# Cross-attention kernel: context split shared between ScalarE and GpSimd, finer waits in the score products, and VectorE's step order with layer norm and mask preparation spread over two steps

A Trainium2 kernel in raw Bass, reviewed for correctness before it was run.

## The reference

~~~python
import numpy as np
import jax
import jax.numpy as jnp
def _softmax(x, axis=-1):
    return jax.nn.softmax(x, axis=axis)
def _gelu(x):
    return jax.nn.gelu(x, approximate=True)
def _silu(x):
    return jax.nn.silu(x)
def _sigmoid(x):
    return jax.nn.sigmoid(x)
def _layernorm(x, axis=-1, eps=1e-05):
    m = jnp.mean(x, axis=axis, keepdims=True)
    v = jnp.var(x, axis=axis, keepdims=True)
    return (x - m) / jnp.sqrt(v + eps)
def _scatter_add(tgt, idx, src, axis=0):
    return tgt.at[idx].add(src)
def _segment_sum(src, seg, n):
    return jax.ops.segment_sum(src, seg, n)
kernel_name = 'mk_xattn_seq_d1_seqx_r4_bcb896'
def setup_inputs(seed: int=0):
    np.random.seed(seed)
    _w = jnp.asarray
    def _rec_inputs():
        import jax
        import jax.numpy as jnp
        _rk = jax.random.key(seed)
        x = -0.0009896 + 1 * jax.random.normal(jax.random.fold_in(_rk, 1), (8, 256, 256), jnp.float32)
        _lenS = 256 - jax.random.randint(jax.random.fold_in(_rk, 7), (8,), 0, max(1, 256 // 4) + 1, jnp.int32)
        _lenS2 = 256 - jax.random.randint(jax.random.fold_in(_rk, 8), (8,), 0, max(1, 256 // 4) + 1, jnp.int32)
        _ctx_768P = jax.random.normal(jax.random.fold_in(_rk, 11), (8, 16, 192), jnp.float32)
        _ctx_768c = jax.random.dirichlet(jax.random.fold_in(_rk, 511), 0.3 * jnp.ones((16,), jnp.float32), (8, 256))
        _ctx_768t = jnp.einsum('bsk,bkd->bsd', _ctx_768c, _ctx_768P)
        _ctx_768t = _ctx_768t * jax.lax.rsqrt(jnp.mean(jnp.square(_ctx_768t)) + 1e-12) * 0.953939
        ctx_768 = 0.00095986 + 0.999812 * (_ctx_768t + 0.3 * jax.random.normal(jax.random.fold_in(_rk, 611), (8, 256, 192), jnp.float32))
        _validS = jnp.arange(256)[None, :] < _lenS[:, None]
        _validS2 = jnp.arange(256)[None, :] < _lenS2[:, None]
        _causal = jnp.tril(jnp.ones((256, 256), dtype=bool))
        mask_BxS2_if1 = jnp.where(jnp.ones((8, 256), dtype=bool), 1, 0).astype(jnp.int32)
        return (x, ctx_768, mask_BxS2_if1)
    x, ctx_768, mask_BxS2_if1 = _rec_inputs()
    def _L0_xattn_setup():
        import jax, jax.numpy as jnp
        import numpy as np
        import math
        H = 8
        D = 256
        D_I = 256
        D_L = 192
        EPS = 1e-05
        key = jax.random.key(seed)
        ks = jax.random.split(key, 8)
        B, NQ, NK = (8, 196, 128)
        img_embed = jax.random.normal(ks[0], (B, NQ, D_I), dtype=jnp.float32)
        sent_embed = jax.random.normal(ks[1], (B, NK, D_L), dtype=jnp.float32)
        atten_mask = jnp.ones((B, NK), dtype=jnp.int32)
        Wq = jax.random.normal(ks[2], (D_I, H * D), dtype=jnp.float32) * (1.0 / math.sqrt(D_I))
        Wk = jax.random.normal(ks[3], (D_L, H * D), dtype=jnp.float32) * (1.0 / math.sqrt(D_L))
        Wv = jax.random.normal(ks[4], (D_L, H * D), dtype=jnp.float32) * (1.0 / math.sqrt(D_L))
        Wo = jax.random.normal(ks[5], (H * D, D_I), dtype=jnp.float32) * (1.0 / math.sqrt(H * D))
        gamma = jnp.ones((D_I,), dtype=jnp.float32)
        beta = jnp.zeros((D_I,), dtype=jnp.float32)
        return {'img_embed': img_embed, 'sent_embed': sent_embed, 'atten_mask': atten_mask, 'Wq': Wq, 'Wk': Wk, 'Wv': Wv, 'Wo': Wo, 'gamma': gamma, 'beta': beta}
    _L0_xattn_all = _L0_xattn_setup()
    _L0_xattn_in = {k: v for k, v in _L0_xattn_all.items() if k in ('Wq', 'Wk', 'Wv', 'Wo', 'gamma', 'beta')}
    del _L0_xattn_all
    return {'x': x, 'ctx_768': ctx_768, 'mask_BxS2_if1': mask_BxS2_if1, 'L0_xattn_Wq': _L0_xattn_in['Wq'], 'L0_xattn_Wk': _L0_xattn_in['Wk'], 'L0_xattn_Wv': _L0_xattn_in['Wv'], 'L0_xattn_Wo': _L0_xattn_in['Wo'], 'L0_xattn_gamma': _L0_xattn_in['gamma'], 'L0_xattn_beta': _L0_xattn_in['beta']}
def reference(x, ctx_768, mask_BxS2_if1, L0_xattn_Wq, L0_xattn_Wk, L0_xattn_Wv, L0_xattn_Wo, L0_xattn_gamma, L0_xattn_beta):
    import jax
    import jax.numpy as jnp
    def _L0_xattn_ref(img_embed, sent_embed, atten_mask, Wq, Wk, Wv, Wo, gamma, beta):
        import jax, jax.numpy as jnp
        import numpy as np
        import math
        H = 8
        D = 256
        D_I = 256
        D_L = 192
        EPS = 1e-05
        B = img_embed.shape[0]
        Q = (img_embed @ Wq).reshape(B, -1, H, D).transpose(0, 2, 1, 3)
        K = (sent_embed @ Wk).reshape(B, -1, H, D).transpose(0, 2, 1, 3)
        V = (sent_embed @ Wv).reshape(B, -1, H, D).transpose(0, 2, 1, 3)
        score = jnp.einsum('bhqd,bhkd->bhqk', Q, K) / math.sqrt(D)
        mask = (atten_mask != 0)[:, None, None, :]
        score = jnp.where(mask, score, -jnp.inf)
        attn = jax.nn.softmax(score, axis=-1)
        ctx = jnp.einsum('bhqk,bhkd->bqhd', attn, V).reshape(B, -1, H * D)
        out = ctx @ Wo + img_embed
        mu = jnp.mean(out, axis=-1, keepdims=True)
        var = jnp.var(out, axis=-1, keepdims=True)
        return (out - mu) * jax.lax.rsqrt(var + EPS) * gamma + beta
    x = _L0_xattn_ref(x, ctx_768, mask_BxS2_if1, L0_xattn_Wq, L0_xattn_Wk, L0_xattn_Wv, L0_xattn_Wo, L0_xattn_gamma, L0_xattn_beta)
    return x
_drawn_inputs = setup_inputs
def setup_inputs(seed=0):
    import zlib
    import numpy as np
    out = dict(_drawn_inputs(seed))
    spreads = {'L0_xattn_gamma': (1.0, 0.2), 'L0_xattn_beta': (0.0, 0.1)}
    factors = {}
    for name, (base, spread) in spreads.items():
        noise = np.random.default_rng([zlib.crc32(name.encode()), seed]).standard_normal(out[name].shape)
        drawn = base * np.exp(spread * noise) if base else spread * noise
        out[name] = jnp.asarray(drawn.astype(out[name].dtype))
    for name, factor in factors.items():
        out[name] = (out[name] * factor).astype(out[name].dtype)
    return out
~~~

## The kernel before

This version passed the check below.

~~~python
from contextlib import ExitStack
import numpy as np
import concourse.bass as bass
from concourse import mybir
F32 = mybir.dt.float32
F32R = mybir.dt.float32r
I32 = mybir.dt.int32
ALU = mybir.AluOpType
ACT = mybir.ActivationFunctionType
P = 128
B = 8
S = 256
KV = 256
H = 8
D = 256
DI = 256
DL = 192
EPS = 1e-5
SCALE = 1.0 / D ** 0.5
UP = DL - P
PAIRS = H // 2
STEPS = B * PAIRS
QT = S // P
KT = KV // P
IT = DI // P
DT = D // P
PW = 2 * P + 2 * UP
MASKED = -3.0e38
LAG = 2
SQ = 32
SQUARES = KV // SQ
ROWS = P // SQ
def attention_kernel(nc, xT, x, ctxT, ctx, mask, wqT, wkT, wvT, wo, gamma, beta, out, scratch):
    es = ExitStack()
    with es:
        def sb(name, shape, dt=F32):
            return es.enter_context(nc.sbuf_tensor(name, shape, dt))
        def bank(name, shape):
            return es.enter_context(nc.psum_tensor(name, shape, F32))
        def sem(name):
            return es.enter_context(nc.semaphore(name))
        wq_raw = sb("wq_raw", [P, H * DT, DI])
        wk_raw = sb("wk_raw", [P, H * DT, DL])
        wv_raw = sb("wv_raw", [P, H * DT, DL])
        wo_raw = sb("wo_raw", [P, H * DT, DI])
        A_hi = sb("A_hi", [P, IT, PAIRS * PW], F32R)
        A_lo = sb("A_lo", [P, IT, PAIRS * PW], F32R)
        CL_hi = sb("CL_hi", [P, H, DI], F32R)
        CL_lo = sb("CL_lo", [P, H, DI], F32R)
        CU_hi = sb("CU_hi", [P, PAIRS, DI], F32R)
        CU_lo = sb("CU_lo", [P, PAIRS, DI], F32R)
        gamma_sb = sb("gamma_sb", [P, DI])
        beta_sb = sb("beta_sb", [P, DI])
        ident = sb("ident", [P, P])
        eps_col = sb("eps_col", [P, QT])
        power_col = sb("power_col", [P, QT])
        xT_raw = sb("xT_raw", [P, IT, S])
        xT_hi = sb("xT_hi", [P, IT, S], F32R)
        xT_lo = sb("xT_lo", [P, IT, S], F32R)
        ctxT_raw = sb("ctxT_raw", [P, 2, KV])
        ctxT_hi = sb("ctxT_hi", [P, 2, KV], F32R)
        ctxT_lo = sb("ctxT_lo", [P, 2, KV], F32R)
        ctx_raw = sb("ctx_raw", [P, KT, DL])
        ctxL_hi = sb("ctxL_hi", [P, KT, P], F32R)
        ctxL_lo = sb("ctxL_lo", [P, KT, P], F32R)
        ctxU = sb("ctxU", [P, KT, 3 * UP], F32R)
        mask_raw = sb("mask_raw", [P, KV], I32)
        mask_low = sb("mask_low", [P, KV])
        mask_bias = sb("mask_bias", [P, KV])
        x_res = sb("x_res", [P, QT, DI])
        gL_hi = sb("gL_hi", [P, 2, S], F32R)
        gL_lo = sb("gL_lo", [P, 2, S], F32R)
        gU = sb("gU", [P, 2, S], F32R)
        neg_scores = sb("neg_scores", [P, 2 * QT, KV])
        neg_max = sb("neg_max", [P, 2 * QT])
        probs = [sb(f"probs{n}", [P, 2 * QT, KV]) for n in range(2)]
        row_sum = sb("row_sum", [P, 2 * QT])
        inv_sum = sb("inv_sum", [P, 2 * QT])
        squares = sb("squares", [P, SQUARES, 2 * QT, SQ])
        pT_raw = [sb(f"pT_raw{n}", [P, KT, ROWS, 2 * QT, SQ]) for n in range(2)]
        pT_hi = sb("pT_hi", [P, KT, 2, S], F32R)
        pT_lo = sb("pT_lo", [P, KT, 2, S], F32R)
        tL_hi = sb("tL_hi", [P, 2, S], F32R)
        tL_lo = sb("tL_lo", [P, 2, S], F32R)
        tU_small = sb("tU_small", [P, S])
        tU = sb("tU", [P, S])
        tU_hi = sb("tU_hi", [P, S], F32R)
        tU_lo = sb("tU_lo", [P, S], F32R)
        y = sb("y", [P, QT, DI])
        y_scaled = sb("y_scaled", [P, QT, DI])
        y_out = sb("y_out", [P, QT, DI])
        stats = sb("stats", [P, QT, 6])
        mean_var = sb("mean_var", [P, QT, 2])
        var_eps = sb("var_eps", [P, QT])
        rstd = sb("rstd", [P, QT])
        score_bank = [bank("score_bank0", [P, QT, KV]), bank("score_bank1", [P, QT, KV])]
        tL_bank = bank("tL_bank", [P, 2, S])
        tU_bank = bank("tU_bank", [P, 2, S])
        gL_bank = bank("gL_bank", [P, 2, S])
        gU_bank = bank("gU_bank", [P, 2, S])
        out_bank = bank("out_bank", [P, QT, DI])
        spare_bank = bank("spare_bank", [P, 2, S])
        fold_banks = [spare_bank, out_bank, tL_bank, tU_bank]
        pT_banks = {STEPS - 2: [gL_bank, gU_bank], STEPS - 1: score_bank}
        q_head_in = [sem(f"q_head_in{h}") for h in range(2)]
        q_weights_in = [sem(f"q_weights_in{j}") for j in range(PAIRS)]
        o_weights_in = [sem(f"o_weights_in{j}") for j in range(PAIRS)]
        affine_in = sem("affine_in")
        xT_in = sem("xT_in")
        ctxT_in = sem("ctxT_in")
        ctx_in = sem("ctx_in")
        mask_in = sem("mask_in")
        x_res_in = sem("x_res_in")
        out_stored = sem("out_stored")
        constants = sem("constants")
        A_product = sem("A_product")
        A_hi_done = sem("A_hi_done")
        A_split = sem("A_split")
        C_product = sem("C_product")
        C_hi_done = sem("C_hi_done")
        C_split = sem("C_split")
        xT_hi_done = sem("xT_hi_done")
        xT_split = sem("xT_split")
        ctxT_hi_done = sem("ctxT_hi_done")
        ctxT_split = sem("ctxT_split")
        ctx_hi_done = sem("ctx_hi_done")
        ctx_split = sem("ctx_split")
        mask_lowered = sem("mask_lowered")
        mask_ready = sem("mask_ready")
        g_product = sem("g_product")
        g_hi_done = sem("g_hi_done")
        g_split = sem("g_split")
        scores_done = sem("scores_done")
        max_done = sem("max_done")
        exp_done = sem("exp_done")
        inv_done = sem("inv_done")
        probs_done = sem("probs_done")
        squares_done = sem("squares_done")
        squares_stored = sem("squares_stored")
        pT_in = [sem(f"pT_in{n}") for n in range(2)]
        pT_done = sem("pT_done")
        pT_hi_done = sem("pT_hi_done")
        pT_split = sem("pT_split")
        t_product = sem("t_product")
        t_hi_done = sem("t_hi_done")
        tU_small_done = sem("tU_small_done")
        tU_summed = sem("tU_summed")
        t_split = sem("t_split")
        out_product = sem("out_product")
        out_bank_read = sem("out_bank_read")
        stats_done = sem("stats_done")
        mean_done = sem("mean_done")
        var_eps_done = sem("var_eps_done")
        rstd_done = sem("rstd_done")
        y_scaled_done = sem("y_scaled_done")
        y_out_done = sem("y_out_done")
        waits_passed = sem("waits_passed")
        pool_waits_passed = sem("pool_waits_passed")
        block = es.enter_context(nc.Block())
        def batch_of(src, b):
            if isinstance(b, int):
                return src[b]
            return src[bass.ds(b, 1)].rearrange("o p a c -> p (o a) c")
        @block.sync
        def _(sp):
            def load_xT(b):
                sp.dma_start(xT_raw[:], batch_of(xT, b)).then_inc(xT_in, 16)
            def load_ctxT(b):
                sp.dma_start(ctxT_raw[:], batch_of(ctxT, b)).then_inc(ctxT_in, 16)
            def load_ctx(b):
                sp.dma_start(ctx_raw[:], batch_of(ctx, b)).then_inc(ctx_in, 16)
            def load_x_res(b):
                sp.dma_start(x_res[:], batch_of(x, b)).then_inc(x_res_in, 16)
            def load_mask(b):
                src = mask[b:b + 1] if isinstance(b, int) else mask[bass.ds(b, 1)]
                sp.dma_start(mask_raw[:], src.broadcast_to((P, KV))).then_inc(mask_in, 16)
            def store_out(b):
                sp.wait_ge(y_out_done, QT * b + QT)
                sp.dma_start(batch_of(out, b), y_out[:]).then_inc(out_stored, 16)
            sp.sem_inc(out_stored, 16)
            for j in range(PAIRS):
                if j > 0:
                    tiles = slice(2 * j * DT, 2 * (j + 1) * DT)
                    sp.dma_start(wk_raw[:, tiles], wkT[:, tiles]).then_inc(q_weights_in[j], 16)
                    sp.dma_start(wq_raw[:, tiles], wqT[:, tiles]).then_inc(q_weights_in[j], 16)
                else:
                    for h in range(2):
                        tiles = slice(h * DT, (h + 1) * DT)
                        sp.dma_start(wk_raw[:, tiles], wkT[:, tiles]).then_inc(q_head_in[h], 16)
                    load_xT(0)
            load_ctxT(0)
            load_mask(0)
            load_ctx(0)
            for j in range(PAIRS):
                tiles = slice(2 * j * DT, 2 * (j + 1) * DT)
                sp.dma_start(wv_raw[:, tiles], wvT[:, tiles]).then_inc(o_weights_in[j], 16)
                sp.dma_start(wo_raw[:, tiles], wo[:, tiles]).then_inc(o_weights_in[j], 16)
            load_x_res(0)
            sp.dma_start(gamma_sb[:], gamma.broadcast_to((P, DI))).then_inc(affine_in, 16)
            sp.dma_start(beta_sb[:], beta.broadcast_to((P, DI))).then_inc(affine_in, 16)
            def load_ahead(b):
                sp.wait_ge(xT_split, b)
                load_xT(b)
                sp.wait_ge(ctxT_split, b)
                load_ctxT(b)
                sp.wait_ge(mask_lowered, b)
                load_mask(b)
            def load_ctx_ahead(b):
                sp.wait_ge(ctx_split, 2 * b)
                load_ctx(b)
            def load_residual(b):
                sp.wait_ge(out_bank_read, b + 1)
                load_x_res(b)
            def carry_squares(t, j, raw_free=True):
                sp.wait_ge(squares_done, 2 * QT * t + 2 * QT)
                sp.dma_start(scratch[j].rearrange("i c k jj r -> (i c) (k jj r)"),
                             squares[:].rearrange("p s n r -> p (s n r)")).then_inc(squares_stored, 16)
                sp.wait_ge(squares_stored, 16 * t + 16)
                if raw_free:
                    sp.wait_ge(pT_split, 2 * (t - 2) + 2)
                for jj in range(ROWS):
                    sp.dma_start(pT_raw[j % 2][SQ * jj:SQ * (jj + 1)].rearrange("c k i n r -> c k i (n r)"),
                                 scratch[j][:, :, :, jj, :].rearrange("i c k r -> c k i r")).then_inc(pT_in[j % 2], 16)
            load_ahead(1)
            carry_squares(0, 0, raw_free=False)
            load_ctx_ahead(1)
            carry_squares(1, 1, raw_free=False)
            for t in range(2, PAIRS + 1):
                carry_squares(t, t % PAIRS)
            with sp.Fori(1, B - 1) as b:
                load_ahead(b + 1)
                carry_squares(PAIRS * b + 1, 1)
                load_ctx_ahead(b + 1)
                load_residual(b)
                carry_squares(PAIRS * b + 2, 2)
                store_out(b - 1)
                carry_squares(PAIRS * b + 3, 3)
                carry_squares(PAIRS * b + 4, 0)
            carry_squares(STEPS - 3, 1)
            load_residual(B - 1)
            store_out(B - 2)
            store_out(B - 1)
            sp.wait_ge(out_stored, 16 * B + 16)
        @block.tensor
        def _(pe):
            def split_products(into, pairs, first=True, last=True, shared=False):
                for n, (stationary, moving) in enumerate(pairs):
                    ins = nc.tensor.matmul(into, stationary, moving, start=first and n == 0,
                                           stop=last and n == len(pairs) - 1, skip_group_check=shared)
                return ins
            def fold_A(h):
                if h < 2:
                    pe.wait_ge(q_head_in[h], 32)
                elif h % 2 == 0:
                    pe.wait_ge(q_weights_in[h // 2], 32)
                if h >= len(fold_banks):
                    pe.wait_ge(A_split, 2 * (h - len(fold_banks)) + 2)
                dst = fold_banks[h % len(fold_banks)][:].rearrange("p a c -> p (a c)")
                for i in range(IT):
                    for d in range(DT):
                        ins = nc.tensor.matmul(dst[:, i * DL:(i + 1) * DL],
                                               wq_raw[:, h * DT + d, i * P:(i + 1) * P],
                                               wk_raw[:, h * DT + d, :], start=d == 0, stop=d == DT - 1)
                ins.then_inc(A_product, 1)
            def fold_C(j):
                pe.wait_ge(o_weights_in[j], 32)
                if j == 0:
                    pe.wait_ge(A_split, 2 * H)
                if j >= 2:
                    pe.wait_ge(C_split, 2 * (j - 2) + 2)
                lower, upper = fold_banks[2 * (j % 2)], fold_banks[2 * (j % 2) + 1]
                for hh in range(2):
                    h = 2 * j + hh
                    for d in range(DT):
                        ins = nc.tensor.matmul(lower[:, hh, :], wv_raw[:, h * DT + d, 0:P],
                                               wo_raw[:, h * DT + d, :], start=d == 0, stop=d == DT - 1)
                ins.then_inc(C_product, 1)
                for hh in range(2):
                    h = 2 * j + hh
                    for d in range(DT):
                        ins = nc.tensor.matmul(upper[hh * UP:(hh + 1) * UP, 0, :],
                                               wv_raw[:, h * DT + d, P:DL],
                                               wo_raw[:, h * DT + d, :], start=d == 0, stop=d == DT - 1)
                ins.then_inc(C_product, 1)
            def query_products(t, j, b):
                if j == 0:
                    pe.wait_ge(xT_split, b + 1)
                col = j * PW
                def tile(into, at):
                    pairs = []
                    for i in range(IT):
                        hi, lo = A_hi[:, i, at:at + P], A_lo[:, i, at:at + P]
                        pairs += [(hi, xT_hi[:, i, :]), (hi, xT_lo[:, i, :]), (lo, xT_hi[:, i, :])]
                    return split_products(into, pairs)
                tile(gU_bank[:, 0, :], col + 2 * P).then_inc(g_product, 1)
                tile(gL_bank[:, 0, :], col)
                tile(gL_bank[:, 1, :], col + P).then_inc(g_product, 1)
            def scores(t, j, b):
                if j == 0:
                    pe.wait_ge(ctxT_split, b + 1)
                for hh in range(2):
                    if hh == 0:
                        pe.wait_ge(g_split, 3 * t + 3)
                    for q in range(QT):
                        rows = slice(q * P, (q + 1) * P)
                        hi, lo, up = gL_hi[:, hh, rows], gL_lo[:, hh, rows], gU[:, hh, rows]
                        ins = split_products(score_bank[hh][:, q, :],
                                             [(hi, ctxT_hi[:, 0, :]), (hi, ctxT_lo[:, 0, :]), (lo, ctxT_hi[:, 0, :]),
                                              (up, ctxT_hi[:, 1, :]), (up, ctxT_lo[:, 1, :])])
                    ins.then_inc(scores_done, 1)
            def transposes(t):
                for hh in range(2):
                    pe.wait_ge(probs_done, 2 * t + 1 + hh)
                    for k in range(KT):
                        for q in range(QT):
                            ins = nc.tensor.transpose(pT_banks[t][hh][:, k, q * P:(q + 1) * P],
                                                      probs[t % 2][:, hh * QT + q, k * P:(k + 1) * P],
                                                      ident[:])
                    ins.then_inc(pT_done, 1)
            def context_products(t, j, b):
                if j == 0:
                    pe.wait_ge(C_split, 2 * PAIRS)
                    pe.wait_ge(ctx_split, 2 * b + 2)
                pe.wait_ge(pT_hi_done, 2 * t + 2)
                pairs = []
                for k in range(KT):
                    pairs += [(ctxL_hi[:, k, :], pT_hi[:, k]), (ctxL_lo[:, k, :], pT_hi[:, k])]
                split_products(tL_bank[:], pairs, last=False)
                pe.wait_ge(pT_split, 2 * t + 2)
                pairs = [(ctxL_hi[:, k, :], pT_lo[:, k]) for k in range(KT)]
                split_products(tL_bank[:], pairs, first=False).then_inc(t_product, 1)
                for hh in range(2):
                    cols = slice(0, 2 * UP) if hh == 0 else slice(UP, 3 * UP)
                    pairs = []
                    for k in range(KT):
                        hi_lo = ctxU[:, k, cols]
                        pairs += [(hi_lo, pT_hi[:, k, hh]), (hi_lo, pT_lo[:, k, hh])]
                    ins = split_products(tU_bank[:, hh, :], pairs)
                ins.then_inc(t_product, 1)
            def output_products(t, j, b):
                if j == 0:
                    pe.wait_ge(out_bank_read, b + 1)
                pe.wait_ge(t_split, 2 * t + 1)
                for q in range(QT):
                    rows = slice(q * P, (q + 1) * P)
                    pairs = []
                    for hh in range(2):
                        hi, lo, h = tL_hi[:, hh, rows], tL_lo[:, hh, rows], 2 * j + hh
                        pairs += [(hi, CL_hi[:, h]), (hi, CL_lo[:, h]), (lo, CL_hi[:, h])]
                    split_products(out_bank[:, q, :], pairs, first=j == 0 and q == 0, last=False, shared=True)
                pe.wait_ge(t_split, 2 * t + 2)
                for q in range(QT):
                    rows = slice(q * P, (q + 1) * P)
                    hi, lo = tU_hi[:, rows], tU_lo[:, rows]
                    pairs = [(hi, CU_hi[:, j]), (hi, CU_lo[:, j]), (lo, CU_hi[:, j])]
                    ins = split_products(out_bank[:, q, :], pairs, first=False, last=j == PAIRS - 1, shared=True)
                ins.then_inc(out_product, 1)
            def step(t, j, b, before=True, after=True):
                jb, bb = (j - LAG) % PAIRS, b - 1 if j < LAG else b
                ja, ba = (j + 1) % PAIRS, b + 1 if j == PAIRS - 1 else b
                scores(t, j, b)
                if before:
                    context_products(t - LAG, jb, bb)
                if after:
                    query_products(t + 1, ja, ba)
                if before:
                    output_products(t - LAG, jb, bb)
            for h in range(H - 2):
                fold_A(h)
            pe.wait_ge(A_split, 4)
            query_products(0, 0, 0)
            for h in range(H - 2, H):
                fold_A(h)
            scores(0, 0, 0)
            fold_C(0)
            query_products(1, 1, 0)
            fold_C(1)
            scores(1, 1, 0)
            fold_C(2)
            query_products(2, 2, 0)
            fold_C(3)
            with pe.Fori(0, B - 1) as b:
                step(PAIRS * b + 2, 2, b)
                step(PAIRS * b + 3, 3, b)
                step(PAIRS * b + 4, 0, b + 1)
                step(PAIRS * b + 5, 1, b + 1)
            step(STEPS - 2, 2, B - 1)
            step(STEPS - 1, 3, B - 1, after=False)
            pe.wait_ge(constants, 3)
            transposes(STEPS - 2)
            transposes(STEPS - 1)
            context_products(STEPS - 2, 2, B - 1)
            output_products(STEPS - 2, 2, B - 1)
            context_products(STEPS - 1, 3, B - 1)
            output_products(STEPS - 1, 3, B - 1)
        @block.scalar
        def _(act):
            def hi_part(dst, src):
                return nc.scalar.activation(dst, src, ACT.Copy)
            def A_hi_part(h):
                act.wait_ge(A_product, h + 1)
                src = fold_banks[h % len(fold_banks)][:].rearrange("p a c -> p (a c)")[:, 0:IT * DL] \
                    .rearrange("p (i f) -> p i f", i=IT)
                low = (h // 2) * PW + (h % 2) * P
                up = (h // 2) * PW + 2 * P + (h % 2) * UP
                hi_part(A_hi[:, :, low:low + P], src[:, :, 0:P]).then_inc(A_hi_done, 1)
                hi_part(A_hi[:, :, up:up + UP], src[:, :, P:DL]).then_inc(A_hi_done, 1)
            def C_hi_part(j):
                lower, upper = fold_banks[2 * (j % 2)], fold_banks[2 * (j % 2) + 1]
                act.wait_ge(C_product, 2 * j + 1)
                hi_part(CL_hi[:, 2 * j:2 * j + 2, :], lower[:]).then_inc(C_hi_done, 1)
                act.wait_ge(C_product, 2 * j + 2)
                hi_part(CU_hi[:, j, :], upper[:, 0, :]).then_inc(C_hi_done, 1)
            def ctxT_hi_part(b):
                act.wait_ge(ctxT_in, 16 * b + 16)
                hi_part(ctxT_hi[:], ctxT_raw[:]).then_inc(ctxT_hi_done, 1)
            def gU_hi_part(t):
                act.wait_ge(g_product, 2 * t + 1)
                hi_part(gU[0:UP, 0, :], gU_bank[0:UP, 0, :]).then_inc(g_hi_done, 1)
                hi_part(gU[UP:P, 1, :], gU_bank[UP:P, 0, :]).then_inc(g_hi_done, 1)
            def gL_hi_part(t):
                act.wait_ge(g_product, 2 * t + 2)
                hi_part(gL_hi[:], gL_bank[:]).then_inc(g_hi_done, 1)
            def exponentials(t, j):
                if not (isinstance(t, int) and t < 2):
                    act.wait_ge(squares_done, 2 * QT * (t - 1))
                for n in range(2 * QT):
                    act.wait_ge(max_done, 4 * t + 1 + n)
                    nc.scalar.activation(probs[j % 2][:, n, :], neg_scores[:, n, :], ACT.Exp,
                                         bias=neg_max[:, n:n + 1], scale=-1.0,
                                         accum_out=row_sum[:, n:n + 1]).then_inc(exp_done, 1)
            def xT_hi_part(b):
                act.wait_ge(xT_in, 16 * b + 16)
                hi_part(xT_hi[:], xT_raw[:]).then_inc(xT_hi_done, 1)
            def pT_hi_part(t, j):
                if isinstance(t, int) and t in pT_banks:
                    for hh in range(2):
                        act.wait_ge(pT_done, 2 * (t - STEPS + 2) + 1 + hh)
                        hi_part(pT_hi[:, :, hh, :], pT_banks[t][hh][:]).then_inc(pT_hi_done, 1)
                    return
                act.wait_ge(pT_in[j % 2], 16 * ROWS // 2 * (t - j % 2) + 16 * ROWS)
                for k in range(KT):
                    hi_part(pT_hi[:, k].rearrange("p hh (q i r) -> p (hh q) i r", q=QT, i=ROWS),
                            pT_raw[j % 2][:, k].rearrange("p i n r -> p n i r")).then_inc(pT_hi_done, 1)
            def t_hi_part(t):
                act.wait_ge(t_product, 2 * t + 1)
                hi_part(tL_hi[:], tL_bank[:]).then_inc(t_hi_done, 1)
                act.wait_ge(t_product, 2 * t + 2)
                nc.scalar.activation(tU_small[0:UP, :], tU_bank[UP:P, 0, :], ACT.Copy).then_inc(tU_small_done, 1)
                nc.scalar.activation(tU_small[UP:P, :], tU_bank[0:UP, 1, :], ACT.Copy).then_inc(tU_small_done, 1)
            def tU_hi_part(t):
                act.wait_ge(tU_summed, 2 * t + 2)
                hi_part(tU_hi[:], tU[:]).then_inc(t_hi_done, 1)
            def step(t, j, b, before=True, after=True):
                exponentials(t, j)
                if j == PAIRS - 1 and after:
                    ctxT_hi_part(b + 1)
                if before:
                    t_hi_part(t - LAG)
                if after:
                    gU_hi_part(t + 1)
                if before:
                    tU_hi_part(t - LAG)
                if after:
                    gL_hi_part(t + 1)
                if j == 2 and after and not (isinstance(b, int) and b == B - 1):
                    xT_hi_part(b + 1)
                pT_hi_part(t - 1, (j - 1) % PAIRS)
            for h in range(2):
                tiles = slice(h * DT, (h + 1) * DT)
                act.dma_start(wq_raw[:, tiles], wqT[:, tiles]).then_inc(q_head_in[h], 16)
            A_hi_part(0)
            A_hi_part(1)
            xT_hi_part(0)
            for h in range(2, H - 2):
                A_hi_part(h)
            gU_hi_part(0)
            gL_hi_part(0)
            ctxT_hi_part(0)
            for h in range(H - 2, H):
                A_hi_part(h)
            exponentials(0, 0)
            C_hi_part(0)
            gU_hi_part(1)
            gL_hi_part(1)
            C_hi_part(1)
            exponentials(1, 1)
            C_hi_part(2)
            gU_hi_part(2)
            gL_hi_part(2)
            C_hi_part(3)
            pT_hi_part(0, 0)
            with act.Fori(0, B - 1) as b:
                step(PAIRS * b + 2, 2, b)
                step(PAIRS * b + 3, 3, b)
                step(PAIRS * b + 4, 0, b + 1)
                step(PAIRS * b + 5, 1, b + 1)
            step(STEPS - 2, 2, B - 1)
            exponentials(STEPS - 1, 3)
            t_hi_part(STEPS - 3)
            tU_hi_part(STEPS - 3)
            for t in (STEPS - 2, STEPS - 1):
                pT_hi_part(t, t % PAIRS)
                t_hi_part(t)
                tU_hi_part(t)
        @block.vector
        def _(dve):
            def waited():
                dve.sem_inc(waits_passed, 1)
            def lo_part(dst, whole, hi):
                return nc.vector.tensor_tensor(dst, whole, hi.bitcast(F32), ALU.subtract)
            def A_lo_part(h):
                src = fold_banks[h % len(fold_banks)][:].rearrange("p a c -> p (a c)")[:, 0:IT * DL] \
                    .rearrange("p (i f) -> p i f", i=IT)
                low = (h // 2) * PW + (h % 2) * P
                up = (h // 2) * PW + 2 * P + (h % 2) * UP
                dve.wait_ge(A_hi_done, 2 * h + 2)
                lo_part(A_lo[:, :, low:low + P], src[:, :, 0:P], A_hi[:, :, low:low + P]).then_inc(A_split, 1)
                lo_part(A_lo[:, :, up:up + UP], src[:, :, P:DL], A_hi[:, :, up:up + UP]).then_inc(A_split, 1)
            def C_lo_part(j):
                lower, upper = fold_banks[2 * (j % 2)], fold_banks[2 * (j % 2) + 1]
                dve.wait_ge(C_hi_done, 2 * j + 1)
                lo_part(CL_lo[:, 2 * j:2 * j + 2, :], lower[:], CL_hi[:, 2 * j:2 * j + 2, :]).then_inc(C_split, 1)
                dve.wait_ge(C_hi_done, 2 * j + 2)
                lo_part(CU_lo[:, j, :], upper[:, 0, :], CU_hi[:, j, :]).then_inc(C_split, 1)
            def mask_part(b):
                dve.wait_ge(mask_in, 16 * b + 16)
                nc.vector.tensor_scalar(mask_low[:], mask_raw[:], 0, MASKED, ALU.is_equal,
                                        ALU.mult).then_inc(mask_lowered, 1)
                dve.wait_ge(mask_lowered, b + 1)
                nc.vector.tensor_scalar(mask_bias[:], mask_low[:], 4.0, None, ALU.mult).then_inc(mask_ready, 1)
            def gU_lo_part(t):
                dve.wait_ge(g_hi_done, 3 * t + 2)
                lo_part(gU[UP:P, 0, :], gU_bank[0:UP, 0, :], gU[0:UP, 0, :]).then_inc(g_split, 1)
                lo_part(gU[0:UP, 1, :], gU_bank[UP:P, 0, :], gU[UP:P, 1, :]).then_inc(g_split, 1)
            def gL_lo_part(t):
                dve.wait_ge(g_hi_done, 3 * t + 3)
                lo_part(gL_lo[:], gL_bank[:], gL_hi[:]).then_inc(g_split, 1)
            def maxima(t, b):
                for hh in range(2):
                    dve.wait_ge(mask_ready, b + 1)
                    dve.wait_ge(scores_done, 2 * t + 1 + hh)
                    waited()
                    for q in range(QT):
                        n = hh * QT + q
                        nc.vector.tensor_tensor_reduce(
                            out=neg_scores[:, n, :], in0=score_bank[hh][:, q, :], in1=mask_bias[:],
                            scale=-SCALE, scalar=3.0e38, op0=ALU.add, op1=ALU.min,
                            accum_out=neg_max[:, n:n + 1]).then_inc(max_done, 1)
            def inverse_sum(t, hh):
                dve.wait_ge(exp_done, 4 * t + QT * (hh + 1))
                nc.vector.reciprocal(inv_sum[:, QT * hh:QT * hh + QT],
                                     row_sum[:, QT * hh:QT * hh + QT]).then_inc(inv_done, 1)
            def transpose_squares(t, j, hh):
                if hh == 0 and not (isinstance(t, int) and t == 0):
                    dve.wait_ge(squares_stored, 16 * t)
                dve.wait_ge(probs_done, 2 * t + 1 + hh)
                for n in range(QT * hh, QT * hh + QT):
                    nc.vector.transpose(squares[:, :, n, :],
                                        probs[j % 2][:, n, :].rearrange("p (s c) -> p s c", c=SQ)) \
                        .then_inc(squares_done, 1)
            def pT_lo_part(t):
                for hh in range(2):
                    dve.wait_ge(pT_hi_done, 2 * t + 1 + hh)
                    lo_part(pT_lo[:, :, hh, :], pT_banks[t][hh][:], pT_hi[:, :, hh, :]).then_inc(pT_split, 1)
            def t_lo_part_lower(t):
                dve.wait_ge(t_hi_done, 2 * t + 1)
                lo_part(tL_lo[:], tL_bank[:], tL_hi[:]).then_inc(t_split, 1)
            def tU_sum(t):
                dve.wait_ge(tU_small_done, 2 * t + 2)
                for hh, part in enumerate((slice(0, UP), slice(UP, P))):
                    nc.vector.tensor_tensor(tU[part, :], tU_bank[part, hh, :], tU_small[part, :],
                                            ALU.add).then_inc(tU_summed, 1)
            def t_lo_part_upper(t):
                dve.wait_ge(t_hi_done, 2 * t + 2)
                lo_part(tU_lo[:], tU[:], tU_hi[:]).then_inc(t_split, 1)
            def add_residual(b):
                dve.wait_ge(x_res_in, 16 * b + 16)
                dve.wait_ge(out_product, PAIRS * b + PAIRS)
                nc.vector.tensor_tensor(y[:], out_bank[:], x_res[:], ALU.add).then_inc(out_bank_read, 1)
            def statistics(b):
                dve.wait_ge(out_bank_read, b + 2)
                for q in range(QT):
                    nc.vector.bn_stats(stats[:, q, :], y[:, q, :]).then_inc(stats_done, 1)
                for q in range(QT):
                    dve.wait_ge(stats_done, QT * b + q + 1)
                    waited()
                    nc.vector.bn_aggr(mean_var[:, q, :], stats[:, q, :]).then_inc(mean_done, 1)
            def normalise(b):
                for q in range(QT):
                    if q == 0:
                        dve.wait_ge(mean_done, QT * b + QT)
                        dve.wait_ge(rstd_done, b + 1)
                    nc.vector.scalar_tensor_tensor(
                        y_scaled[:, q, :], y[:, q, :], mean_var[:, q, 0:1], gamma_sb[:],
                        ALU.subtract, ALU.mult).then_inc(y_scaled_done, 1)
                dve.wait_ge(out_stored, 16 * b + 16)
                for q in range(QT):
                    dve.wait_ge(y_scaled_done, QT * b + q + 1)
                    nc.vector.scalar_tensor_tensor(
                        y_out[:, q, :], y_scaled[:, q, :], rstd[:, q:q + 1], beta_sb[:],
                        ALU.mult, ALU.add).then_inc(y_out_done, 1)
            def step(t, j, b, before=True, after=True, ends=None):
                by_squares = not (isinstance(t, int) and t in pT_banks)
                if ends is not None:
                    add_residual(ends)
                maxima(t, b)
                if ends is not None:
                    statistics(ends)
                for hh in range(2):
                    inverse_sum(t, hh)
                if before:
                    t_lo_part_lower(t - LAG)
                if by_squares:
                    transpose_squares(t, j, 0)
                if before:
                    tU_sum(t - LAG)
                if after:
                    gU_lo_part(t + 1)
                if before:
                    t_lo_part_upper(t - LAG)
                if after:
                    gL_lo_part(t + 1)
                if by_squares:
                    transpose_squares(t, j, 1)
                if j == PAIRS - 1 and after:
                    mask_part(b + 1)
                if ends is not None:
                    normalise(ends)
            dve.sem_inc(out_bank_read, 1)
            for h in range(H - 2):
                A_lo_part(h)
            gU_lo_part(0)
            gL_lo_part(0)
            for h in range(H - 2, H):
                A_lo_part(h)
            mask_part(0)
            maxima(0, 0)
            inverse_sum(0, 0)
            inverse_sum(0, 1)
            C_lo_part(0)
            gU_lo_part(1)
            gL_lo_part(1)
            C_lo_part(1)
            transpose_squares(0, 0, 0)
            transpose_squares(0, 0, 1)
            maxima(1, 0)
            inverse_sum(1, 0)
            inverse_sum(1, 1)
            C_lo_part(2)
            gU_lo_part(2)
            gL_lo_part(2)
            transpose_squares(1, 1, 0)
            transpose_squares(1, 1, 1)
            C_lo_part(3)
            dve.wait_ge(affine_in, 32)
            for t in range(2, PAIRS + 2):
                step(t, t % PAIRS, t // PAIRS)
            with dve.Fori(1, B - 1) as b:
                step(PAIRS * b + 2, 2, b, ends=b - 1)
                step(PAIRS * b + 3, 3, b)
                step(PAIRS * b + 4, 0, b + 1)
                step(PAIRS * b + 5, 1, b + 1)
            step(STEPS - 2, 2, B - 1, ends=B - 2)
            step(STEPS - 1, 3, B - 1, after=False)
            for t in (STEPS - 2, STEPS - 1):
                pT_lo_part(t)
                t_lo_part_lower(t)
                tU_sum(t)
                t_lo_part_upper(t)
            add_residual(B - 1)
            statistics(B - 1)
            normalise(B - 1)
        @block.gpsimd
        def _(pool):
            nc.gpsimd.memset(ident[:], 0.0).then_inc(constants, 1)
            nc.gpsimd.memset(eps_col[:], EPS)
            nc.gpsimd.memset(power_col[:], -0.5).then_inc(constants, 1)
            pool.wait_ge(constants, 2)
            nc.gpsimd.affine_select(out=ident[:], in_=ident[:], compare_op=ALU.not_equal, fill=1.0, base=0,
                                    pattern=[[-1, P]], channel_multiplier=1).then_inc(constants, 1)
            def normalise_probs(t, j):
                for hh in range(2):
                    rows = slice(QT * hh, QT * hh + QT)
                    inv = inv_sum[:, rows].rearrange("p (n o) -> p n o", o=1).broadcast_to((P, QT, KV))
                    pool.wait_ge(inv_done, 2 * t + 1 + hh)
                    nc.gpsimd.tensor_tensor(probs[j % 2][:, rows, :], probs[j % 2][:, rows, :], inv, ALU.mult) \
                        .then_inc(probs_done, 1)
            def deviation(b):
                pool.wait_ge(mean_done, QT * b + QT)
                nc.gpsimd.tensor_tensor(var_eps[:], mean_var[:, :, 1], eps_col[:], ALU.add).then_inc(var_eps_done, 1)
                pool.wait_ge(var_eps_done, b + 1)
                nc.gpsimd.tensor_tensor(rstd[:], var_eps[:], power_col[:], ALU.pow).then_inc(rstd_done, 1)
            def waited():
                pool.sem_inc(pool_waits_passed, 1)
            def lo_part(dst, whole, hi):
                return nc.gpsimd.tensor_tensor(dst, whole, hi.bitcast(F32), ALU.subtract)
            def xT_lo_part(b):
                pool.wait_ge(xT_hi_done, b + 1)
                lo_part(xT_lo[:], xT_raw[:], xT_hi[:]).then_inc(xT_split, 1)
            def pT_lo_part(t, j):
                for k in range(KT):
                    pool.wait_ge(pT_hi_done, 2 * t + 1 + k)
                    nc.gpsimd.tensor_tensor(
                        pT_lo[:, k].rearrange("p hh (q i r) -> p (hh q) i r", q=QT, i=ROWS),
                        pT_raw[j % 2][:, k].rearrange("p i n r -> p n i r"),
                        pT_hi[:, k].rearrange("p hh (q i r) -> p (hh q) i r", q=QT, i=ROWS).bitcast(F32),
                        ALU.subtract).then_inc(pT_split, 1)
            def ctxT_lo_part(b):
                pool.wait_ge(ctxT_hi_done, b + 1)
                lo_part(ctxT_lo[:], ctxT_raw[:], ctxT_hi[:]).then_inc(ctxT_split, 1)
            def split_ctx(b, last=None):
                pool.wait_ge(ctx_in, 16 * b + 16)
                if last is not None:
                    pool.wait_ge(t_product, 2 * last + 2)
                waited()
                lower, upper = ctx_raw[:, :, 0:P], ctx_raw[:, :, P:DL]
                nc.gpsimd.tensor_copy(ctxL_hi[:], lower).then_inc(ctx_hi_done, 1)
                nc.gpsimd.tensor_copy(ctxU[:, :, 0:UP], upper).then_inc(ctx_hi_done, 1)
                nc.gpsimd.tensor_copy(ctxU[:, :, 2 * UP:3 * UP], upper).then_inc(ctx_hi_done, 1)
                pool.wait_ge(ctx_hi_done, 3 * b + 3)
                lo_part(ctxL_lo[:], lower, ctxL_hi[:]).then_inc(ctx_split, 1)
                lo_part(ctxU[:, :, UP:2 * UP], upper, ctxU[:, :, 0:UP]).then_inc(ctx_split, 1)
            def step(t, j, b, ends=None):
                normalise_probs(t, j)
                if j == PAIRS - 1 and not (isinstance(b, int) and b == B - 1):
                    ctxT_lo_part(b + 1)
                if j == 1 and not (isinstance(b, int) and b == 0):
                    split_ctx(b, PAIRS * b - 1)
                if ends is not None:
                    deviation(ends)
                if j == 2 and not (isinstance(b, int) and b == B - 1):
                    xT_lo_part(b + 1)
                pT_lo_part(t - 1, (j - 1) % PAIRS)
            xT_lo_part(0)
            ctxT_lo_part(0)
            split_ctx(0)
            normalise_probs(0, 0)
            for t in range(1, PAIRS + 2):
                step(t, t % PAIRS, t // PAIRS)
            with pool.Fori(1, B - 1) as b:
                step(PAIRS * b + 2, 2, b, ends=b - 1)
                step(PAIRS * b + 3, 3, b)
                step(PAIRS * b + 4, 0, b + 1)
                step(PAIRS * b + 5, 1, b + 1)
            step(STEPS - 2, 2, B - 1, ends=B - 2)
            normalise_probs(STEPS - 1, 3)
            deviation(B - 1)
def kernel(x, ctx_768, mask_BxS2_if1, L0_xattn_Wq, L0_xattn_Wk, L0_xattn_Wv, L0_xattn_Wo, L0_xattn_gamma,
           L0_xattn_beta):
    import concourse.bacc as bacc
    from concourse.bass_utils import run_bass_kernel_spmd
    def tiles(a):
        *lead, rows, cols = a.shape
        return np.ascontiguousarray(np.moveaxis(a.reshape(*lead, rows // P, P, cols), -3, -2))
    x, ctx, mask = np.asarray(x), np.asarray(ctx_768), np.asarray(mask_BxS2_if1)
    wq, wk, wv, wo = (np.asarray(w) for w in (L0_xattn_Wq, L0_xattn_Wk, L0_xattn_Wv, L0_xattn_Wo))
    ctxT = ctx.transpose(0, 2, 1)
    arrays = {
        "xT": tiles(x.transpose(0, 2, 1)),
        "x": tiles(x),
        "ctxT": tiles(np.concatenate([ctxT, ctxT[:, P:]], axis=1)),
        "ctx": tiles(ctx),
        "mask": np.ascontiguousarray(mask),
        "wqT": tiles(wq.T),
        "wkT": tiles(wk.T),
        "wvT": tiles(wv.T),
        "wo": tiles(wo),
        "gamma": np.asarray(L0_xattn_gamma).reshape(1, DI),
        "beta": np.asarray(L0_xattn_beta).reshape(1, DI),
    }
    nc = bacc.Bacc("TRN2", target_bir_lowering=False, num_devices=1)
    inputs = {f"in_{name}": a for name, a in arrays.items()}
    args = [nc.dram_tensor(name, a.shape, mybir.dt.from_np(a.dtype), kind="ExternalInput").ap()
            for name, a in inputs.items()]
    out = nc.dram_tensor("out", (B, P, QT, DI), F32, kind="ExternalOutput").ap()
    scratch = nc.dram_tensor("scratch", (PAIRS, ROWS, SQ, KT, ROWS, 2 * QT * SQ), F32, kind="Internal").ap()
    attention_kernel(nc, *args, out, scratch)
    result = run_bass_kernel_spmd(nc, [inputs], core_ids=[0])
    rows = result.results[0]["out"]
    return np.ascontiguousarray(rows.transpose(0, 2, 1, 3)).reshape(B, S, DI)
~~~

## The change

The change shortens the critical path of each head-pair step. The score products start with the terms that need only the high parts and the upper rows, and wait for the low part of `gL` just before the one product that uses it. GpSimd's three context copies become ScalarE copies, leaving GpSimd only the two subtractions. VectorE handles the residual and statistics at `j == 2` and the centring and normalising at `j == 3`, lowers the mask one step earlier, and takes the upper-context and `gU` work ahead of the first square transposes.

~~~diff
--- before.py
+++ after.py
@@ -154,9 +154,8 @@
         rstd_done = sem("rstd_done")
         y_scaled_done = sem("y_scaled_done")
         y_out_done = sem("y_out_done")
         waits_passed = sem("waits_passed")
-        pool_waits_passed = sem("pool_waits_passed")
         block = es.enter_context(nc.Block())
         def batch_of(src, b):
             if isinstance(b, int):
                 return src[b]
@@ -299,15 +298,19 @@
                 if j == 0:
                     pe.wait_ge(ctxT_split, b + 1)
                 for hh in range(2):
                     if hh == 0:
-                        pe.wait_ge(g_split, 3 * t + 3)
+                        pe.wait_ge(g_hi_done, 3 * t + 3)
+                        pe.wait_ge(g_split, 3 * t + 2)
                     for q in range(QT):
                         rows = slice(q * P, (q + 1) * P)
                         hi, lo, up = gL_hi[:, hh, rows], gL_lo[:, hh, rows], gU[:, hh, rows]
-                        ins = split_products(score_bank[hh][:, q, :],
-                                             [(hi, ctxT_hi[:, 0, :]), (hi, ctxT_lo[:, 0, :]), (lo, ctxT_hi[:, 0, :]),
-                                              (up, ctxT_hi[:, 1, :]), (up, ctxT_lo[:, 1, :])])
+                        split_products(score_bank[hh][:, q, :],
+                                       [(up, ctxT_hi[:, 1, :]), (up, ctxT_lo[:, 1, :]),
+                                        (hi, ctxT_hi[:, 0, :]), (hi, ctxT_lo[:, 0, :])], last=False)
+                        if hh == 0 and q == 0:
+                            pe.wait_ge(g_split, 3 * t + 3)
+                        ins = split_products(score_bank[hh][:, q, :], [(lo, ctxT_hi[:, 0, :])], first=False)
                     ins.then_inc(scores_done, 1)
             def transposes(t):
                 for hh in range(2):
                     pe.wait_ge(probs_done, 2 * t + 1 + hh)
@@ -441,8 +444,14 @@
                 act.wait_ge(pT_in[j % 2], 16 * ROWS // 2 * (t - j % 2) + 16 * ROWS)
                 for k in range(KT):
                     hi_part(pT_hi[:, k].rearrange("p hh (q i r) -> p (hh q) i r", q=QT, i=ROWS),
                             pT_raw[j % 2][:, k].rearrange("p i n r -> p n i r")).then_inc(pT_hi_done, 1)
+            def ctx_hi_part(b):
+                act.wait_ge(ctx_in, 16 * b + 16)
+                lower, upper = ctx_raw[:, :, 0:P], ctx_raw[:, :, P:DL]
+                hi_part(ctxL_hi[:], lower).then_inc(ctx_hi_done, 1)
+                hi_part(ctxU[:, :, 0:UP], upper).then_inc(ctx_hi_done, 1)
+                hi_part(ctxU[:, :, 2 * UP:3 * UP], upper).then_inc(ctx_hi_done, 1)
             def t_hi_part(t):
                 act.wait_ge(t_product, 2 * t + 1)
                 hi_part(tL_hi[:], tL_bank[:]).then_inc(t_hi_done, 1)
                 act.wait_ge(t_product, 2 * t + 2)
@@ -464,8 +473,10 @@
                 if after:
                     gL_hi_part(t + 1)
                 if j == 2 and after and not (isinstance(b, int) and b == B - 1):
                     xT_hi_part(b + 1)
+                if j == 1:
+                    ctx_hi_part(b)
                 pT_hi_part(t - 1, (j - 1) % PAIRS)
             for h in range(2):
                 tiles = slice(h * DT, (h + 1) * DT)
                 act.dma_start(wq_raw[:, tiles], wqT[:, tiles]).then_inc(q_head_in[h], 16)
@@ -484,8 +495,9 @@
             gU_hi_part(1)
             gL_hi_part(1)
             C_hi_part(1)
             exponentials(1, 1)
+            ctx_hi_part(0)
             C_hi_part(2)
             gU_hi_part(2)
             gL_hi_part(2)
             C_hi_part(3)
@@ -522,12 +534,13 @@
                 dve.wait_ge(C_hi_done, 2 * j + 1)
                 lo_part(CL_lo[:, 2 * j:2 * j + 2, :], lower[:], CL_hi[:, 2 * j:2 * j + 2, :]).then_inc(C_split, 1)
                 dve.wait_ge(C_hi_done, 2 * j + 2)
                 lo_part(CU_lo[:, j, :], upper[:, 0, :], CU_hi[:, j, :]).then_inc(C_split, 1)
-            def mask_part(b):
+            def lower_mask(b):
                 dve.wait_ge(mask_in, 16 * b + 16)
                 nc.vector.tensor_scalar(mask_low[:], mask_raw[:], 0, MASKED, ALU.is_equal,
                                         ALU.mult).then_inc(mask_lowered, 1)
+            def finish_mask(b):
                 dve.wait_ge(mask_lowered, b + 1)
                 nc.vector.tensor_scalar(mask_bias[:], mask_low[:], 4.0, None, ALU.mult).then_inc(mask_ready, 1)
             def gU_lo_part(t):
                 dve.wait_ge(g_hi_done, 3 * t + 2)
@@ -585,57 +598,62 @@
                 for q in range(QT):
                     dve.wait_ge(stats_done, QT * b + q + 1)
                     waited()
                     nc.vector.bn_aggr(mean_var[:, q, :], stats[:, q, :]).then_inc(mean_done, 1)
-            def normalise(b):
+            def centre(b):
                 for q in range(QT):
                     if q == 0:
                         dve.wait_ge(mean_done, QT * b + QT)
-                        dve.wait_ge(rstd_done, b + 1)
                     nc.vector.scalar_tensor_tensor(
                         y_scaled[:, q, :], y[:, q, :], mean_var[:, q, 0:1], gamma_sb[:],
                         ALU.subtract, ALU.mult).then_inc(y_scaled_done, 1)
+            def normalise(b):
+                dve.wait_ge(rstd_done, b + 1)
                 dve.wait_ge(out_stored, 16 * b + 16)
                 for q in range(QT):
                     dve.wait_ge(y_scaled_done, QT * b + q + 1)
                     nc.vector.scalar_tensor_tensor(
                         y_out[:, q, :], y_scaled[:, q, :], rstd[:, q:q + 1], beta_sb[:],
                         ALU.mult, ALU.add).then_inc(y_out_done, 1)
             def step(t, j, b, before=True, after=True, ends=None):
                 by_squares = not (isinstance(t, int) and t in pT_banks)
-                if ends is not None:
+                if ends is not None and j == 2:
                     add_residual(ends)
                 maxima(t, b)
-                if ends is not None:
+                if ends is not None and j == 2:
                     statistics(ends)
-                for hh in range(2):
-                    inverse_sum(t, hh)
+                inverse_sum(t, 0)
+                if ends is not None and j == 3:
+                    centre(ends)
+                inverse_sum(t, 1)
+                if ends is not None and j == 3:
+                    normalise(ends)
+                if j == 3 and after:
+                    finish_mask(b + 1)
                 if before:
                     t_lo_part_lower(t - LAG)
-                if by_squares:
-                    transpose_squares(t, j, 0)
-                if before:
                     tU_sum(t - LAG)
                 if after:
                     gU_lo_part(t + 1)
                 if before:
                     t_lo_part_upper(t - LAG)
+                if by_squares:
+                    transpose_squares(t, j, 0)
                 if after:
                     gL_lo_part(t + 1)
                 if by_squares:
                     transpose_squares(t, j, 1)
-                if j == PAIRS - 1 and after:
-                    mask_part(b + 1)
-                if ends is not None:
-                    normalise(ends)
+                if j == 2 and not (isinstance(b, int) and b == B - 1):
+                    lower_mask(b + 1)
             dve.sem_inc(out_bank_read, 1)
             for h in range(H - 2):
                 A_lo_part(h)
             gU_lo_part(0)
             gL_lo_part(0)
             for h in range(H - 2, H):
                 A_lo_part(h)
-            mask_part(0)
+            lower_mask(0)
+            finish_mask(0)
             maxima(0, 0)
             inverse_sum(0, 0)
             inverse_sum(0, 1)
             C_lo_part(0)
@@ -657,20 +675,21 @@
             for t in range(2, PAIRS + 2):
                 step(t, t % PAIRS, t // PAIRS)
             with dve.Fori(1, B - 1) as b:
                 step(PAIRS * b + 2, 2, b, ends=b - 1)
-                step(PAIRS * b + 3, 3, b)
+                step(PAIRS * b + 3, 3, b, ends=b - 1)
                 step(PAIRS * b + 4, 0, b + 1)
                 step(PAIRS * b + 5, 1, b + 1)
             step(STEPS - 2, 2, B - 1, ends=B - 2)
-            step(STEPS - 1, 3, B - 1, after=False)
+            step(STEPS - 1, 3, B - 1, after=False, ends=B - 2)
             for t in (STEPS - 2, STEPS - 1):
                 pT_lo_part(t)
                 t_lo_part_lower(t)
                 tU_sum(t)
                 t_lo_part_upper(t)
             add_residual(B - 1)
             statistics(B - 1)
+            centre(B - 1)
             normalise(B - 1)
         @block.gpsimd
         def _(pool):
             nc.gpsimd.memset(ident[:], 0.0).then_inc(constants, 1)
@@ -690,10 +709,8 @@
                 pool.wait_ge(mean_done, QT * b + QT)
                 nc.gpsimd.tensor_tensor(var_eps[:], mean_var[:, :, 1], eps_col[:], ALU.add).then_inc(var_eps_done, 1)
                 pool.wait_ge(var_eps_done, b + 1)
                 nc.gpsimd.tensor_tensor(rstd[:], var_eps[:], power_col[:], ALU.pow).then_inc(rstd_done, 1)
-            def waited():
-                pool.sem_inc(pool_waits_passed, 1)
             def lo_part(dst, whole, hi):
                 return nc.gpsimd.tensor_tensor(dst, whole, hi.bitcast(F32), ALU.subtract)
             def xT_lo_part(b):
                 pool.wait_ge(xT_hi_done, b + 1)
@@ -708,34 +725,26 @@
                         ALU.subtract).then_inc(pT_split, 1)
             def ctxT_lo_part(b):
                 pool.wait_ge(ctxT_hi_done, b + 1)
                 lo_part(ctxT_lo[:], ctxT_raw[:], ctxT_hi[:]).then_inc(ctxT_split, 1)
-            def split_ctx(b, last=None):
-                pool.wait_ge(ctx_in, 16 * b + 16)
-                if last is not None:
-                    pool.wait_ge(t_product, 2 * last + 2)
-                waited()
+            def ctx_lo_part(b):
+                pool.wait_ge(ctx_hi_done, 3 * b + 3)
                 lower, upper = ctx_raw[:, :, 0:P], ctx_raw[:, :, P:DL]
-                nc.gpsimd.tensor_copy(ctxL_hi[:], lower).then_inc(ctx_hi_done, 1)
-                nc.gpsimd.tensor_copy(ctxU[:, :, 0:UP], upper).then_inc(ctx_hi_done, 1)
-                nc.gpsimd.tensor_copy(ctxU[:, :, 2 * UP:3 * UP], upper).then_inc(ctx_hi_done, 1)
-                pool.wait_ge(ctx_hi_done, 3 * b + 3)
                 lo_part(ctxL_lo[:], lower, ctxL_hi[:]).then_inc(ctx_split, 1)
                 lo_part(ctxU[:, :, UP:2 * UP], upper, ctxU[:, :, 0:UP]).then_inc(ctx_split, 1)
             def step(t, j, b, ends=None):
                 normalise_probs(t, j)
                 if j == PAIRS - 1 and not (isinstance(b, int) and b == B - 1):
                     ctxT_lo_part(b + 1)
-                if j == 1 and not (isinstance(b, int) and b == 0):
-                    split_ctx(b, PAIRS * b - 1)
+                if j == 1:
+                    ctx_lo_part(b)
                 if ends is not None:
                     deviation(ends)
                 if j == 2 and not (isinstance(b, int) and b == B - 1):
                     xT_lo_part(b + 1)
                 pT_lo_part(t - 1, (j - 1) % PAIRS)
             xT_lo_part(0)
             ctxT_lo_part(0)
-            split_ctx(0)
             normalise_probs(0, 0)
             for t in range(1, PAIRS + 2):
                 step(t, t % PAIRS, t // PAIRS)
             with pool.Fori(1, B - 1) as b:
~~~

## The check

The check is the build for the chip, then a run in the instruction-level simulator with its race detector on. The run must end, and the outputs must be finite and agree with the reference within bounds. The ways it can end:

A. it passes
B. a data race: two accesses to the same memory (SBUF, PSUM or DRAM) that nothing orders, a PSUM bank conflict among them
C. a semaphore race: a wait that different increments can meet, or an increment or clear that is not ordered with a wait and can change what the wait sees
D. deadlock or hang: instructions wait on each other for ever, whether the build finds the cycle, the simulator stops, or the run times out
E. NaN or inf turns up in an output or on the way
F. wrong values: finite, but they differ from the reference by more than the check allows
G. a read of memory that was never written or still holds another tile's data, or an access out of bounds
H. the build refuses the kernel: no space, an operand or instruction that the hardware rules do not allow, or a check of the builder such as low-precision accumulation
I. the chip stops the program with an error

## The review, before the run

**Scores.** PE now starts on `pe.wait_ge(g_hi_done, 3 * t + 3)` and `pe.wait_ge(g_split, 3 * t + 2)`. These cover all three ScalarE writes and both `gU` low writes. The `lo` product comes after `3 * t + 3`, which also covers hh=1 and q=1. `score_bank` reuse is safe because `gU_lo_part(t)` follows `maxima(t-1)` on VectorE. Reuse of `gL_bank` and `gU_bank` is safe because `query_products(t+1)` follows the full wait. Each accumulation group still has one start and one stop.

**Context split.** `ctx_hi_part(b)` runs in ScalarE's step t=4b+1, after `t_hi_part(4b-1)` has waited for `t_product` 8b. PE's last reads of the old context are therefore finished. GpSimd follows through `ctx_hi_done` 3b+3. Batch 0 is handled once in each prologue, and batches 1 to 7 once each. `ctx_raw` is reloaded only after `ctx_split`, which follows the ScalarE reads. Safe.

**Mask.** `lower_mask(b+1)` at j=2 needs `load_mask(b+1)`, which sync issues no later than the start of its iteration b. `finish_mask(b+1)` comes after `maxima(4b+3)` and before `maxima(4b+4)`. Batches 0 to 7 appear once each.

**Layer norm buffers.** `y`, `y_scaled` and `mean_var` are rewritten only one batch later, after `normalise`. For b=6, `out_stored` must reach 112, and 16 + 6·16 = 112. `store_out(b-1)` now waits for step 4b+3, but nothing VectorE needs before that point comes from a later sync instruction. No cycle was found.

**`inv_sum`, the place deserving least trust.** VectorE writes it in `inverse_sum(t, hh)`, and GpSimd reads it in `normalise_probs(t, j)`. There is one copy, so the write for t+1 must follow GpSimd's read for t.

In ordinary steps the order comes from `dve.wait_ge(probs_done, 2 * t + 1 + hh)` in `transpose_squares`. STEPS is 32. For t=30, `by_squares` is false because 30 is in `pT_banks`, so VectorE has no such wait in that step.

Before the change, step 30 ended with `normalise(6)`, which waited for `rstd_done` 7. GpSimd raises that in `deviation(6)`, after `normalise_probs(30, 2)`, so it ordered the pair incidentally. Now `normalise(ends)` sits in step 31, after both `inverse_sum(31, 0)` and `inverse_sum(31, 1)`. `centre(6)` waits only on `mean_done`, which is VectorE's own.

Looking for another path from GpSimd's read at t=30 to VectorE's write at t=31:
- VectorE's remaining waits on other engines are `t_hi_done`, `tU_small_done`, `g_hi_done`, `scores_done` 63/64 and `exp_done` 126/128. All come from ScalarE or PE.
- ScalarE before `exponentials(31)` depends on PE, on VectorE's squares through t=29, and on `pT_in` for t=29. That load waits for `pT_split` 56, raised in GpSimd's step 28.
- PE before the end of `scores(31)` has waited for `pT_split` only up to 58, raised in GpSimd's step 29. The wait for 60 is in `context_products(29)`, after `scores(31)`. The wait for `probs_done` 61 is in `transposes(30)`, later still.

No chain exists. The reciprocal writing `inv_sum[:, 0:2]` for t=31 is unordered with GpSimd's multiply reading those columns for t=30, and columns 2:4 have the same gap. Timing probably keeps them apart, so values would likely be right. A detector based on ordering should still report it. The overview page of the Trainium skill treats engines as parallel unless semaphores join them.

**Other buffers.** `row_sum`, `neg_max` and `neg_scores` remain ordered by `max_done` and `exp_done`. `probs` is guarded by `squares_done`. `tU`, `tU_small` and the `t` banks keep their chains under the new order.

**Numerics and build.** Only the order of summation in the scores changes. A wait inside an accumulation group already occurs in `context_products`. Shapes and dtypes are of kinds already used.

Chances: A 15%, B 77%, C 2%, D 2%, E 0.5%, F 1%, G 1%, H 1%, I 0.5%.

Forecast: B

## The result

The version failed with a data race.

~~~text
RaceCondition: Single-core race (core 0)
WRITE(inv_sum) without proper synchronization with prior op READ(inv_sum) which is Pool instruction #172, but this WRITE is only synchronized with Pool instructions through #171.
Prior Instruction I-2277 :  PL TensorTensor wait:S[inv_done]>=61 out=[dt.float32@probs0_set:[[1024, 128], [1, 512]]] in=[dt.float32@probs0_set:[[1024, 128], [1, 512]], dt.float32@inv_sum_set:[[4, 128], [1, 2], [0, 256]]] op=AluOpType.mult  update:S[probs_done]++1
Current Instruction I-2041 : DVE Reciprocal wait:S[exp_done]>=126 out=[dt.float32@inv_sum_set:[[4, 128], [1, 2]]] in=[dt.float32@row_sum_set:[[4, 128], [1, 2]]]  update:S[inv_done]++1
~~~

## The repair

A later version passed the same check. Against the failing version:

~~~diff
--- before.py
+++ after.py
@@ -561,6 +561,8 @@
                             scale=-SCALE, scalar=3.0e38, op0=ALU.add, op1=ALU.min,
                             accum_out=neg_max[:, n:n + 1]).then_inc(max_done, 1)
             def inverse_sum(t, hh):
+                if isinstance(t, int) and t == STEPS - 1:
+                    dve.wait_ge(probs_done, 2 * t - 1 + hh)
                 dve.wait_ge(exp_done, 4 * t + QT * (hh + 1))
                 nc.vector.reciprocal(inv_sum[:, QT * hh:QT * hh + QT],
                                      row_sum[:, QT * hh:QT * hh + QT]).then_inc(inv_done, 1)
~~~

## Why

**What the message names.** In `normalise_probs`, the wait is `pool.wait_ge(inv_done, 2 * t + 1 + hh)`. A value of 61 gives t=30, hh=0. In `inverse_sum`, the wait is `dve.wait_ge(exp_done, 4 * t + QT * (hh + 1))`. A value of 126 with QT=2 gives t=31, hh=0. So VectorE's reciprocal for step 31 rewrites the first two columns of `inv_sum`, and nothing orders it after GpSimd's multiply for step 30, which reads them. `inv_sum` has a single copy.

**What orders this pair elsewhere.** In steps up to 29, `transpose_squares` contains `dve.wait_ge(probs_done, 2 * t + 1 + hh)`. VectorE passes it before the next step's reciprocals. Steps 30 and 31 are in `pT_banks`, so `by_squares` is false there and the wait is absent.

**How the old code was covered at step 30.** There `step(STEPS - 2, 2, B - 1, ends=B - 2)` ended in `normalise(6)`, which waited for `rstd_done` 7. GpSimd raises that in `deviation(6)`, placed after `normalise_probs(30, 2)`. A layer-norm wait therefore also protected `inv_sum`.

**What the change did.** It split `normalise` and moved both parts to `j == 3`. In step 31, `centre(6)` stands between the two `inverse_sum` calls and waits only for `mean_done`, which VectorE itself raises. `normalise(6)`, with the `rstd_done` wait, stands after both calls. The ordering wait now comes after the writes it used to precede.

**Why the order stops one instruction short.** Before `scores(31)`, PE runs `context_products(28)`, which waits for `pT_split` 58. The second instruction of `pT_lo_part(28)` raises that value, and it is GpSimd's last in step 29. The order reaches VectorE through waits such as the one for `scores_done` in `maxima(31)`. The next GpSimd instruction is the step-30 multiply for hh=0. This matches "only synchronized with Pool instructions through #171", although the numbers 171 and 172 were not counted out here. PE's waits for `pT_split` 60 and `probs_done` 61 come after `scores(31)`.

**The repair.** The added wait supplies the missing order. For t=31, `dve.wait_ge(probs_done, 2 * t - 1 + hh)` waits for 61 at hh=0 and 62 at hh=1. Those are the increments that the two step-30 multiplies make on completion, so each half of `inv_sum` is written only after its reader has finished. The guard `isinstance(t, int) and t == STEPS - 1` limits the wait to the two writes of step 31, which lacked it.

This is a cure, since it adds the missing dependency. It creates no cycle: the multiplies need `inv_done` 61 and 62, which VectorE raised in step 30, before it reaches this wait. The repair leaves every other part of the change as it was, so the new score order, the ScalarE context split and the mask move did not have to be touched for the check to pass.

**What is not settled.** The tool reported only hh=0. That the hh=1 pair was open too follows from the code, not from a report. The output does not show whether the two accesses overlapped in simulated time or whether any value was wrong.

## On a chip

The hazard is real on a chip: the Trainium skill's architecture overview says that the engines run in parallel and synchronise only through semaphores, and the code gives this pair none. If the reciprocal landed first, step 30's probabilities (batch 7, head pair 2) would be scaled by step 31's sums, with no error raised by anything in the code. Nothing shown says whether the timing ever allows it.

## The review in hindsight

The forecast was right, down to the buffer, the two engines and the two steps. The deciding step was asking what orders the reuse of `inv_sum` in a step that lacks its usual wait: "For t=30, `by_squares` is false because 30 is in `pT_banks`, so VectorE has no such wait in that step."

The review then found the substitute in the old code, `rstd_done` 7, and saw that `normalise(ends)` now follows both reciprocals. It also followed other routes through ScalarE, PE and the loads, and gave the semaphore values at which the nearest ones fall short. Its finding that PE had waited for `pT_split` only up to 58 agrees with the tool's report that the order stops one GpSimd instruction short.

The remark that "Timing probably keeps them apart" remains an estimate; the run did not test it.

## What to carry to other kernels

When a wait moves to a later place, list everything it ordered, including buffers unrelated to its name: here a layer-norm wait was also, at one step, the only guard on a softmax buffer. Check the peeled last steps separately, because a branch that skips work there also skips the waits inside it. For each single-copy buffer, find a chain from the reader's completion to the next write, and count the semaphore values along it.
